# A change to a kernel

A Trainium2 kernel in Tile for eight cores. Each change is traced through the code before it is run; then its result is given, and at the end why.

## The inputs

From the reference program:

~~~python
kernel_name = 'mk_rec_standalone_d1_rec_r8_c9d8d2'
_drawn_inputs = setup_float32
def setup_float32(seed: int=0):
    np.random.seed(seed)
    _w = jnp.asarray
    def _rec_inputs():
        import jax
        import jax.numpy as jnp
        _rk = jax.random.key(0)
        r_x = -0.0002422 + 0.999987 * jax.random.normal(jax.random.fold_in(_rk, 1), (2048, 50, 32), jnp.float32)
        return r_x
    r_x = _rec_inputs()
    def _L0_rec_setup():
        import jax, jax.numpy as jnp
        import numpy as np
        B, N, D, T, HOPS = (2048, 50, 32, 2, 1)
        key = jax.random.key(0)
        ks = jax.random.split(key, 12)
        s = 0.05
        return {'x': jax.random.normal(ks[0], (B, N, D), jnp.float32), 'masker_param': jax.random.normal(ks[1], (T, N * D, N * N), jnp.float32) * s, 'masker_bias': jax.random.normal(ks[2], (T, N * N), jnp.float32) * s, 'weight': jax.random.normal(ks[3], (HOPS, D, D), jnp.float32) * s, 'w_ih': jax.random.normal(ks[4], (3 * D, D), jnp.float32) * s, 'w_hh': jax.random.normal(ks[5], (3 * D, D), jnp.float32) * s, 'b_ih': jax.random.normal(ks[6], (3 * D,), jnp.float32) * s, 'b_hh': jax.random.normal(ks[7], (3 * D,), jnp.float32) * s, 'bn_gamma': jnp.ones((T * N * D,), jnp.float32), 'bn_beta': jnp.zeros((T * N * D,), jnp.float32), 'ln_gamma': jnp.ones((T, N, D), jnp.float32), 'ln_beta': jnp.zeros((T, N, D), jnp.float32), 'attn_w': jax.random.normal(ks[8], (1, D), jnp.float32) * s, 'attn_b': jax.random.normal(ks[9], (1,), jnp.float32) * s}
    _L0_rec_all = _L0_rec_setup()
    _L0_rec_in = {k: v for k, v in _L0_rec_all.items() if k in ('masker_param', 'masker_bias', 'weight', 'w_ih', 'w_hh', 'b_ih', 'b_hh', 'bn_gamma', 'bn_beta', 'ln_gamma', 'ln_beta', 'attn_w', 'attn_b')}
    del _L0_rec_all
    return {'r_x': r_x, 'L0_rec_masker_param': _L0_rec_in['masker_param'], 'L0_rec_masker_bias': _L0_rec_in['masker_bias'], 'L0_rec_weight': _L0_rec_in['weight'], 'L0_rec_w_ih': _L0_rec_in['w_ih'], 'L0_rec_w_hh': _L0_rec_in['w_hh'], 'L0_rec_b_ih': _L0_rec_in['b_ih'], 'L0_rec_b_hh': _L0_rec_in['b_hh'], 'L0_rec_bn_gamma': _L0_rec_in['bn_gamma'], 'L0_rec_bn_beta': _L0_rec_in['bn_beta'], 'L0_rec_ln_gamma': _L0_rec_in['ln_gamma'], 'L0_rec_ln_beta': _L0_rec_in['ln_beta'], 'L0_rec_attn_w': _L0_rec_in['attn_w'], 'L0_rec_attn_b': _L0_rec_in['attn_b']}
def setup_float32(seed=0):
    import zlib
    import numpy as np
    out = dict(_drawn_inputs(seed))
    spreads = {'L0_rec_bn_gamma': (1.0, 0.2),
     'L0_rec_bn_beta': (0.0, 0.1),
     'L0_rec_ln_gamma': (1.0, 0.2),
     'L0_rec_ln_beta': (0.0, 0.1)}
    factors = {'L0_rec_masker_param': 4.958,
     'L0_rec_masker_bias': 8.0,
     'L0_rec_b_ih': 5.531,
     'L0_rec_b_hh': 5.806}
    for name, (base, spread) in spreads.items():
        noise = np.random.default_rng([zlib.crc32(name.encode()), seed]).standard_normal(out[name].shape)
        drawn = base * np.exp(spread * noise) if base else spread * noise
        out[name] = jnp.asarray(drawn.astype(out[name].dtype))
    for name, factor in factors.items():
        out[name] = (out[name] * factor).astype(out[name].dtype)
    return out
def setup_inputs():
    return {k: jnp.asarray(v).astype(jnp.bfloat16) for k, v in setup_float32(0).items()}
~~~

## The kernel

This version passes the check below.

~~~python
import numpy as np
import concourse.bass as bass
import concourse.tile as tile
from concourse import mybir
from concourse.masks import make_identity
F32 = mybir.dt.float32
BF = mybir.dt.bfloat16
AF = mybir.ActivationFunctionType
OP = mybir.AluOpType
AX = mybir.AxisListType
ET = mybir.EngineType
def input_shard_spec():
    return {"r_x": (("core_a", "core_b", "hbm"), None, None)}
def bcast(ap, axis, n):
    a = ap.unsqueeze(axis)
    shape = list(a.shape)
    shape[axis] = n
    return a.to_broadcast(shape)
def kernel(tc, ins, outs):
    nc = tc.nc
    with (
        tc.sbuf_pool(name="const", bufs=1) as cp,
        tc.sbuf_pool(name="wpool", bufs=3) as wpool,
        tc.sbuf_pool(name="work", bufs=3) as wk,
        tc.sbuf_pool(name="big", bufs=1) as bg,
        tc.psum_pool(name="psum", bufs=8) as pp,
        tc.manual_schedule(engines={ET.PE, ET.Pool, ET.Activation, ET.DVE}),
    ):
        body(nc, tc, ins, outs, cp, wpool, wk, bg, pp)
def body(nc, tc, ins, outs, cp, wpool, wk, bg, pp):
    out = outs[0]
    x = ins["r_x"]
    wp = ins["L0_rec_masker_param"]
    wb = ins["L0_rec_masker_bias"]
    NB, N, D, T = 256, 50, 32, 2
    ND = N * D
    NP = 25
    NL = 50
    GRP = [list(range(8))]
    PH = [(0, 20), (20, 36), (36, 50)]
    Y = bg.tile([128, 2, 2, 32, 50], BF, name="Y")
    Yf = Y[:].rearrange("p t h d n -> p (t h d n)")
    x_sb = Yf[:, 3200:6400].rearrange("p (h e) -> p h e", h=2)
    xr3 = x.rearrange("(p h) n d -> h p (n d)", h=2)
    nc.sync.dma_start(out=x_sb[:, 0, :], in_=xr3[0])
    wtiles = {}
    def load_w(Q, split=False):
        L0, L1 = 4 * Q, min(4 * Q + 4, NL)
        w = wpool.tile([128, 13, 400], BF, name="w")
        for t in range(T):
            a, b = max(L0, NP * t), min(L1, NP * t + NP)
            if a >= b:
                continue
            o = slice(100 * (a - L0), 100 * (b - L0))
            s = wp[t, :, 100 * (a - NP * t) : 100 * (b - NP * t)]
            nc.sync.dma_start(out=w[:, 0:6, o], in_=s[0:768, :].rearrange("(k p) f -> p k f", p=128))
            nc.sync.dma_start(out=w[:, 6:12, o], in_=s[768:1536, :].rearrange("(k p) f -> p k f", p=128))
            if split:
                nc.sync.dma_start(out=x_sb[:, 1, :], in_=xr3[1])
            nc.sync.dma_start(out=w[0:64, 12, o], in_=s[1536:1600, :])
            nc.sync.dma_start(
                out=w[64:65, 12, o], in_=wb[t : t + 1, 100 * (a - NP * t) : 100 * (b - NP * t)]
            )
        wtiles[Q] = w
    load_w(0, split=True)
    load_w(1)
    load_w(2)
    ident = cp.tile([128, 128], BF, name="ident")
    make_identity(nc, ident[:])
    wsm = cp.tile([96, 3, D], BF, name="wsm")
    nc.vector.memset(wsm[:], 0.0)
    nc.gpsimd.dma_start(out=wsm[0:96, 0, :], in_=ins["L0_rec_w_ih"][:, :])
    nc.gpsimd.dma_start(out=wsm[0:96, 1, :], in_=ins["L0_rec_w_hh"][:, :])
    nc.gpsimd.dma_start(out=wsm[0:32, 2, :], in_=ins["L0_rec_weight"][0, :, :])
    bb = cp.tile([3, 2, D], BF, name="bb")
    nc.gpsimd.dma_start(out=bb[:, 0, :], in_=ins["L0_rec_b_ih"].rearrange("(g d) -> g d", g=3))
    nc.gpsimd.dma_start(out=bb[:, 1, :], in_=ins["L0_rec_b_hh"].rearrange("(g d) -> g d", g=3))
    awr = cp.tile([1, 33], BF, name="awr")
    nc.gpsimd.dma_start(out=awr[:, 0:32], in_=ins["L0_rec_attn_w"][:, :])
    nc.gpsimd.dma_start(out=awr[:, 32:33], in_=ins["L0_rec_attn_b"].rearrange("(o d) -> o d", o=1))
    h_sb = bg.tile([128, NL, 128], BF, name="h_sb")
    nat = h_sb[0:50, 0:4, :].rearrange("p v (h e) -> p v h e", h=2)
    nc.gpsimd.dma_start(
        out=nat[:, 0, 0, :], in_=ins["L0_rec_bn_gamma"].rearrange("(l e) -> l e", e=64)
    )
    nc.gpsimd.dma_start(
        out=nat[:, 1, 0, :], in_=ins["L0_rec_bn_beta"].rearrange("(l e) -> l e", e=64)
    )
    lnp = [ins["L0_rec_ln_gamma"], ins["L0_rec_ln_beta"]]
    for k in range(2):
        nc.gpsimd.dma_start(
            out=nat[:, 2 + k, 0, :], in_=lnp[k].rearrange("t (p r) d -> (t p) (r d)", r=2)
        )
    xblk = bg.tile([128, 128, 2, 64], BF, name="xblk")
    xbz = xblk[:].rearrange("p b s e -> p (b s e)").bitcast(F32)
    nc.gpsimd.memset(xbz[:, 0:4096], 0.0)
    zero = cp.tile([128, 1], F32, name="zero")
    nc.vector.memset(zero[:], 0.0)
    nc.scalar.copy(xbz[:, 4096:8192].unsqueeze(1), bcast(zero[:], 2, 4096))
    CL = cp.tile([100, 2, 2, 2, 32], BF, name="CL")
    nc.vector.memset(CL[:], 0.0)
    onh = cp.tile([100, 2], BF, name="onh")
    xn = x.rearrange("(p h) n d -> h n p d", h=2)
    def load_xb(h, r):
        with nc.allow_non_contiguous_dma(reason="64 B rows of x"):
            nc.sync.dma_start(
                out=xblk[64 * r : 64 * r + 50, :, 1 - h, 32 * r : 32 * r + 32], in_=xn[h]
            )
    def load_cl():
        for k in range(2):
            for h in range(2):
                nc.sync.dma_start(
                    out=CL[50 * h : 50 * h + 50, :, h, k, :], in_=lnp[k].rearrange("t n d -> n t d")
                )
    load_xb(0, 0)
    adjb = []
    for s in range(3):
        a = bg.tile([128, 2, 8, 64], BF, name=f"adj{s}")
        nc.vector.memset(a[:, :, :, 50:64], 0.0)
        adjb.append(a)
    xT = bg.tile([128, 13, 2, 128], BF, name="xT")
    nc.vector.memset(xT[64:128, 12, :, :], 0.0)
    nc.vector.memset(xT[64:65, 12, :, :], 1.0)
    def x_trans(h):
        for g in range(0, 13, 4):
            n = min(4, 13 - g)
            pt = pp.tile([128, 8, 128], BF, name="ps")
            for s in range(n):
                kt = g + s
                w = 128 if kt < 12 else 64
                nc.tensor.transpose(pt[0:w, s, :], x_sb[:, h, kt * 128 : kt * 128 + w], ident[:])
            if g == 12:
                nc.vector.tensor_copy(xT[0:64, 12, h, :], pt[0:64, 0, :])
            else:
                nc.vector.tensor_copy(xT[:, g : g + n, h, :], pt[:, 0:n, :])
    def warm(n):
        pt = pp.tile([128, 8, 128], BF, name="ps")
        for s in range(n):
            nc.tensor.transpose(pt[:, s % 8, :], ident[:], ident[:])
    warm(22)
    x_trans(0)
    warm(18)
    adjT = bg.tile([128, NL, 2, 128], BF, name="adjT")
    GA = [bg.tile([128, NL, 128], BF, name=f"GA{i}") for i in range(2)]
    xG = bg.tile([128, 28, 128], BF, name="xG")
    def main(Q, h, mid=None, midk=6):
        npr = min(4, NL - 4 * Q)
        nn, nw = 2 * npr, 100 * npr
        w = wtiles[Q]
        ps = pp.tile([128, 512], F32, name="ps")
        for kt in range(13):
            K = 128 if kt < 12 else 65
            nc.tensor.matmul(
                ps[:, 0:nw], lhsT=xT[0:K, kt, h, :], rhs=w[0:K, kt, 0:nw],
                start=(kt == 0), stop=(kt == 12),
            )
            if kt == midk and mid is not None:
                mid()
        a = adjb[Q % 3]
        nc.scalar.activation(
            a[:, h, 0:nn, 0:50], ps[:, 0:nw].rearrange("p (n m) -> p n m", m=50), AF.Relu
        )
    nrs = {}
    def norm(Q, split=0, steps=(0, 1, 2, 3)):
        npr = min(4, NL - 4 * Q)
        nn = 2 * npr
        a = adjb[Q % 3]
        if (Q, split) not in nrs:
            nrs[Q, split] = wk.tile([128, 2, 8], F32, name="rs")
        hs = slice(split - 1, split) if split else slice(0, 2)
        r = nrs[Q, split][:, hs, 0:nn]
        if 0 in steps:
            nc.vector.tensor_reduce(out=r, in_=a[:, hs, 0:nn, 0:50], axis=AX.X, op=OP.add)
        if 1 in steps:
            nc.vector.tensor_scalar(r, r, 1e-6, None, op0=OP.add)
        if 2 in steps:
            nc.vector.reciprocal(r, r)
        if 3 in steps:
            for h in range(hs.start, hs.stop):
                eng = nc.vector if split else nc.gpsimd
                eng.tensor_tensor(
                    a[:, h, 0:nn, 0:50], a[:, h, 0:nn, 0:50], bcast(nrs[Q, split][:, h, 0:nn], 2, 50), op=OP.mult
                )
    def trans(Q):
        npr = min(4, NL - 4 * Q)
        a = adjb[Q % 3]
        pt = pp.tile([128, 8, 128], BF, name="ps")
        for s in range(npr):
            for h in range(2):
                nc.tensor.transpose(
                    pt[:, 2 * s + h, :], a[:, h, 2 * s : 2 * s + 2, :].rearrange("p a m -> p (a m)"),
                    ident[:],
                )
        nc.vector.tensor_copy(
            adjT[:, 4 * Q : 4 * Q + npr].rearrange("p l h b -> p (l h) b"), pt[:, 0 : 2 * npr, :]
        )
    def agg(ph, b0, nb, eng="b"):
        L0, L1 = PH[ph]
        n2 = 2 * (L1 - L0)
        ps = pp.tile([128, 512], F32, name="ps")
        for i in range(nb):
            nc.tensor.matmul(
                ps[:, i * n2 : i * n2 + n2],
                lhsT=xblk[:, b0 + i].rearrange("p s e -> p (s e)"),
                rhs=adjT[:, L0:L1, :, b0 + i], start=True, stop=True,
            )
        pv = ps[:, 0 : nb * n2].rearrange("p (b l h) -> p l h b", b=nb, h=2)
        e1 = nc.scalar.copy if eng == "a" else nc.vector.tensor_copy
        e0 = nc.vector.tensor_copy if eng == "v" else nc.scalar.copy
        e1(GA[1][0:64, L0:L1, b0 : b0 + nb], pv[0:64, :, 1, :])
        e0(GA[0][64:128, L0:L1, b0 : b0 + nb], pv[64:128, :, 0, :])
    stt = [cp.tile([128, 2, b - a], F32, name=f"stt{i}") for i, (a, b) in enumerate(PH)]
    gst = {}
    gn = {}
    bst = [cp.tile([128, b - a, 6], F32, name=f"bst{i}") for i, (a, b) in enumerate(PH)]
    def ginfo(Q):
        L0 = 4 * Q
        npr = min(4, NL - L0)
        ph = [i for i, (a, b) in enumerate(PH) if a <= L0 < b][0]
        p0 = L0 if L0 < 25 else L0 - 25
        return L0, L0 + npr, npr, npr * 128, ph, L0 - PH[ph][0], p0
    def gPE(Q):
        L0, L1, npr, e, ph, lo, p0 = ginfo(Q)
        pg = [pp.tile([128, 512], F32, name="ps") for _ in range(3)]
        for g in (0, 2, 1):
            for s in range(2):
                nc.tensor.matmul(
                    pg[g][64 * s : 64 * s + 64, 0:e], lhsT=WS[:, s, g, :], rhs=GA[s][:, L0:L1, :],
                    start=True, stop=True,
                )
        gst[Q] = (pg, [wk.tile([128, 512], BF, name=f"{c}_") for c in "rzp"])
    def gR(Q):
        e = ginfo(Q)[3]
        pg, (r_, z_, p_) = gst[Q]
        nc.scalar.activation(r_[:, 0:e], pg[0][:, 0:e], AF.Sigmoid, bias=bias[:, 0:1])
    def gP(Q):
        e = ginfo(Q)[3]
        pg, (r_, z_, p_) = gst[Q]
        nc.scalar.activation(p_[:, 0:e], pg[2][:, 0:e], AF.Identity, bias=bias[:, 2:3])
    def gM(Q):
        e = ginfo(Q)[3]
        pg, (r_, z_, p_) = gst[Q]
        nc.vector.tensor_mul(r_[:, 0:e], p_[:, 0:e], r_[:, 0:e])
    def gF(Q):
        e = ginfo(Q)[3]
        pg, (r_, z_, p_) = gst[Q]
        nc.vector.scalar_tensor_tensor(
            r_[:, 0:e], in0=pg[2][:, 0:e], scalar=bias[:, 2:3], in1=r_[:, 0:e], op0=OP.add, op1=OP.mult
        )
    def gZ(Q):
        e = ginfo(Q)[3]
        pg, (r_, z_, p_) = gst[Q]
        nc.scalar.activation(z_[:, 0:e], pg[1][:, 0:e], AF.Sigmoid, bias=bias[:, 1:2])
    def gA(Q):
        gPE(Q)
        gR(Q)
        gP(Q)
        gM(Q)
        gZ(Q)
    def gT(Q):
        e = ginfo(Q)[3]
        pg, (r_, z_, p_) = gst[Q]
        n_ = wk.tile([128, 512], BF, name="n_")
        nc.scalar.activation(n_[:, 0:e], r_[:, 0:e], AF.Tanh)
        gn[Q] = n_
    def gD(Q, steps=(0, 1, 2), eng=None, cols=None):
        eng = nc.vector if eng is None else eng
        L0, L1, npr, e, ph, lo, p0 = ginfo(Q)
        n_ = gn[Q]
        z_, p_ = gst[Q][1][1:]
        c0_, c1_ = (0, npr) if cols is None else cols
        f = slice(c0_ * 128, c1_ * 128)
        xv = xG[:, p0 + c0_ : p0 + c1_, :].rearrange("p l b -> p (l b)")
        hv = h_sb[:, L0 + c0_ : L0 + c1_, :].rearrange("p l b -> p (l b)")
        for k in steps:
            if k == 0:
                eng.tensor_tensor(p_[:, f], xv, n_[:, f], op=OP.subtract)
            elif k == 1:
                eng.tensor_tensor(p_[:, f], z_[:, f], p_[:, f], op=OP.mult)
            else:
                eng.tensor_tensor(hv, n_[:, f], p_[:, f], op=OP.add)
    def gB(Q):
        gT(Q)
        gD(Q)
    def gC(Q, cols=None):
        L0, L1, npr, e, ph, lo, p0 = ginfo(Q)
        for j in range(npr) if cols is None else cols:
            nc.vector.bn_stats(out=bst[ph][:, lo + j, :], in_=h_sb[:, L0 + j, :])
    def fin(ph):
        n = PH[ph][1] - PH[ph][0]
        bv = bst[ph][:].rearrange("p l (e k) -> p (l e) k", e=2)
        tq = cp.tile([128, n, 2], F32, name=f"tq{ph}")
        tqv = tq[:].rearrange("p l e -> p (l e)")
        nc.vector.tensor_mul(tqv, bv[:, :, 1], bv[:, :, 1])
        nc.vector.tensor_tensor(stt[ph][:, 0, :], bst[ph][:, :, 1], bst[ph][:, :, 4], op=OP.add)
        nc.vector.scalar_tensor_tensor(tqv, in0=bv[:, :, 2], scalar=1.0 / 64, in1=tqv, op0=OP.mult, op1=OP.add)
        nc.vector.tensor_tensor(stt[ph][:, 1, :], tq[:, :, 0], tq[:, :, 1], op=OP.add)
    ab_ = {}
    cs = {}
    mhalf = cp.tile([128, 20], F32, name="mhalf")
    nc.vector.memset(mhalf[:], -0.5)
    def bn_exchange(ph):
        nc2 = 2 * (PH[ph][1] - PH[ph][0])
        stall = cp.tile([128, 8, nc2], F32, name=f"stall{ph}")
        with tc.collective(replica_groups=GRP, shared_outs=[stall[:]], sems=1) as cc:
            (recv,) = cc.sems
            cc.remote_dma_broadcast_einops(
                stall[:], stt[ph][:].rearrange("p a b -> p (a b)"), remote_sem=recv,
                repeat="R p f -> S p R f",
            )
            cc.wait_inc(recv, 16, acquire=[stall[:]])
        ab_[ph] = stall
    def bn_sum(ph):
        n = PH[ph][1] - PH[ph][0]
        sg = cp.tile([128, 2 * n], F32, name=f"sg{ph}")
        nc.vector.tensor_reduce(
            out=sg[:], in_=ab_[ph][:].rearrange("p r f -> p f r"), axis=AX.X, op=OP.add
        )
        ab_[ph] = sg
    def bn_coef(ph, root=True, fill=()):
        fill = list(fill)
        def gap():
            if fill:
                exe([fill.pop(0)])
        L0, L1 = PH[ph]
        n = L1 - L0
        sg = ab_[ph]
        pf = pp.tile([128, 512], F32, name="ps")
        nc.tensor.matmul(pf[:, 0 : 2 * n], lhsT=Ff[:], rhs=sg[:], start=True, stop=True)
        nmean = cp.tile([128, n], F32, name=f"mean{ph}")
        gap()
        nc.vector.tensor_scalar_mul(nmean[:], pf[:, 0:n], -1.0 / 32)
        gap()
        m2 = cp.tile([128, n], F32, name=f"m2{ph}")
        nc.vector.tensor_mul(m2[:], nmean[:], nmean[:])
        gap()
        var = cp.tile([128, n], F32, name=f"var{ph}")
        nc.vector.scalar_tensor_tensor(
            var[:], in0=pf[:, n : 2 * n], scalar=1.0 / 32, in1=m2[:], op0=OP.mult, op1=OP.subtract
        )
        gap()
        nc.vector.tensor_scalar(var[:], var[:], 0.0, 1e-5, op0=OP.max, op1=OP.add)
        a_ = cp.tile([128, n], F32, name=f"a{ph}")
        ab_[ph] = (a_, nmean, var)
        if root:
            bn_sqrt(ph)
        nc.vector.tensor_mul(nmean[:], nmean[:], prm[:, 0, L0:L1])
    def bn_sqrt(ph):
        a_, nmean, var = ab_[ph]
        n = PH[ph][1] - PH[ph][0]
        if ph > 0:
            nc.scalar.activation(var[:], var[:], AF.Sqrt)
        else:
            nc.gpsimd.tensor_tensor(a_[:], var[:], mhalf[:, 0:n], op=OP.pow)
    def bn_coef2(ph, steps=(0, 1, 2, 3)):
        L0, L1 = PH[ph]
        n = L1 - L0
        a_, nmean, var = ab_[ph]
        if 0 in steps:
            if ph > 0:
                nc.vector.reciprocal(a_[:], var[:])
        if ph not in cs:
            cs[ph] = cp.tile([128, n], F32, name=f"c{ph}")
        c_ = cs[ph]
        if 1 in steps:
            nc.vector.tensor_mul(c_[:], a_[:], nmean[:])
        if 2 in steps:
            nc.vector.tensor_mul(a_[:], a_[:], prm[:, 0, L0:L1])
        if 3 in steps:
            nc.vector.tensor_add(c_[:], prm[:, 1, L0:L1], c_[:])
            ab_[ph] = (a_, c_)
    later = []
    S = cp.tile([128, NL, 8], F32, name="S")
    XE = ["p", "ppppppaaaaavvvvv", "vapvapvvapvvap"]
    def xprep(ph, lo, hi, only="vap"):
        L0 = PH[ph][0]
        a_, c_ = ab_[ph]
        for L in range(lo, hi):
            k = L - L0
            e = XE[ph][k % len(XE[ph])]
            if e not in only:
                continue
            if e == "a":
                nc.scalar.activation(
                    h_sb[:, L, :], h_sb[:, L, :], AF.Identity, scale=a_[:, k : k + 1], bias=c_[:, k : k + 1]
                )
            else:
                eng = nc.gpsimd if e == "p" else nc.vector
                eng.tensor_scalar(
                    h_sb[:, L, :], h_sb[:, L, :], a_[:, k : k + 1], c_[:, k : k + 1], op0=OP.mult, op1=OP.add
                )
    def qprep(eng, lo, hi):
        eng.tensor_mul(adjT[:, lo:hi, 0, :], h_sb[:, lo:hi, :], h_sb[:, lo:hi, :])
    def yprep(ph, lo, hi):
        xprep(ph, lo, hi)
        qprep(nc.gpsimd if ph == 0 else nc.vector, lo, hi)
    zt = {}
    def y_mm(lo, hi):
        ps = pp.tile([128, 512], F32, name="ps")
        pv = ps[:, 0 : (hi - lo) * 136].rearrange("p (l e) -> p l e", e=136)
        zt[lo] = pv
        for j in range(hi - lo):
            nc.tensor.matmul(pv[:, j, 0:134], lhsT=h_sb[:, lo + j, :], rhs=DG[:, lo + j, :], start=True, stop=True)
            nc.tensor.matmul(pv[:, j, 134:136], lhsT=adjT[:, lo + j, 0, :], rhs=m2b[:], start=True, stop=True)
    def y_s(lo, hi):
        nc.vector.tensor_copy(S[:, lo:hi, :], zt[lo][:, :, 128:136])
    def y_e(lo, hi):
        t, p0 = lo // 25, lo % 25
        nc.scalar.copy(
            Y[:, t, :, :, 2 * p0 : 2 * p0 + 2 * (hi - lo)].rearrange("p h d (l r) -> p l (h d) r", r=2),
            zt[lo][:, :, 0:128].rearrange("p l (e r) -> p l e r", r=2),
        )
    def ystage_split(cuts):
        tiles = []
        for lo, hi in cuts:
            ps = pp.tile([128, 512], F32, name="ps")
            pv = ps[:, 0 : (hi - lo) * 136].rearrange("p (l e) -> p l e", e=136)
            tiles.append(pv)
            for j in range(hi - lo):
                nc.tensor.matmul(
                    pv[:, j, 0:134], lhsT=h_sb[:, lo + j, :], rhs=DG[:, lo + j, :], start=True, stop=True
                )
        for (lo, hi), pv in zip(cuts, tiles):
            for j in range(hi - lo):
                nc.tensor.matmul(
                    pv[:, j, 134:136], lhsT=adjT[:, lo + j, 0, :], rhs=m2b[:], start=True, stop=True
                )
            nc.vector.tensor_copy(S[:, lo:hi, :], pv[:, :, 128:136])
        for (lo, hi), pv in zip(cuts, tiles):
            zt[lo] = pv
            if lo >= 42:
                continue
            t, p0 = lo // 25, lo % 25
            nc.scalar.copy(
                Y[:, t, :, :, 2 * p0 : 2 * p0 + 2 * (hi - lo)].rearrange("p h d (l r) -> p l (h d) r", r=2),
                pv[:, :, 0:128].rearrange("p l (e r) -> p l e r", r=2),
            )
    def ystage(ph, lo, hi, order="s"):
        n = hi - lo
        t, p0 = lo // 25, lo % 25
        q_ = adjT[:, lo:hi, 0, :]
        ps = pp.tile([128, 512], F32, name="ps")
        pv = ps[:, 0 : n * 136].rearrange("p (l e) -> p l e", e=136)
        for j in range(n):
            nc.tensor.matmul(pv[:, j, 0:134], lhsT=h_sb[:, lo + j, :], rhs=DG[:, lo + j, :], start=True, stop=True)
            nc.tensor.matmul(pv[:, j, 134:136], lhsT=q_[:, j, :], rhs=m2b[:], start=True, stop=True)
        if order in "sn":
            nc.vector.tensor_copy(S[:, lo:hi, :], pv[:, :, 128:136])
        if order == "n":
            later.append((lo, hi, pv))
            return
        nc.scalar.copy(
            Y[:, t, :, :, 2 * p0 : 2 * p0 + 2 * n].rearrange("p h d (l r) -> p l (h d) r", r=2),
            pv[:, :, 0:128].rearrange("p l (e r) -> p l e r", r=2),
        )
        if order == "y":
            nc.vector.tensor_copy(S[:, lo:hi, :], pv[:, :, 128:136])
    def y_later():
        for lo, hi, pv in later:
            t, p0 = lo // 25, lo % 25
            nc.scalar.copy(
                Y[:, t, :, :, 2 * p0 : 2 * p0 + 2 * (hi - lo)].rearrange("p h d (l r) -> p l (h d) r", r=2),
                pv[:, :, 0:128].rearrange("p l (e r) -> p l e r", r=2),
            )
        later.clear()
    main(0, 0, mid=lambda: x_trans(1), midk=10)
    main(0, 1)
    norm(0)
    identf = cp.tile([128, 128], F32, name="identf")
    nc.vector.tensor_copy(identf[:], ident[:])
    Ff = cp.tile([128, 128], F32, name="Ff")
    for h in range(2):
        nc.vector.tensor_add(Ff[:, 64 * h : 64 * h + 64], identf[:, 0:64], identf[:, 64:128])
    m4 = cp.tile([128, 4], F32, name="m4")
    nc.vector.tensor_reduce(
        out=m4[:], in_=ident[:].rearrange("p (q d) -> p q d", q=4), axis=AX.X, op=OP.add
    )
    on1 = cp.tile([100, 2], F32, name="on1")
    nc.vector.tensor_reduce(out=on1[:, 0:1], in_=ident[0:100, 0:50], axis=AX.X, op=OP.add)
    nc.vector.tensor_reduce(out=on1[:, 1:2], in_=ident[0:100, 50:100], axis=AX.X, op=OP.add)
    nc.vector.tensor_copy(onh[:], on1[:])
    m2b = cp.tile([128, 2], BF, name="m2b")
    nc.vector.tensor_copy(m2b[:, 0:1], m4[:, 0:1])
    nc.vector.tensor_add(m2b[:, 0:1], m4[:, 0:1], m4[:, 1:2])
    nc.vector.tensor_add(m2b[:, 1:2], m4[:, 2:3], m4[:, 3:4])
    ones_f = cp.tile([128, 128], BF, name="ones_f")
    nc.vector.memset(ones_f[:], 1.0)
    xg_s = Yf[:, 0:3200].rearrange("b (p h e) -> b p h e", p=25, h=2)
    nc.gpsimd.tensor_copy(
        xg_s.rearrange("b p h e -> b h p e"), x_sb.rearrange("b h (p e) -> b h p e", e=64)
    )
    main(1, 0)
    bsum = cp.tile([3, 4, D], F32, name="bsum")
    bs1 = cp.tile([3, D], F32, name="bs1")
    nc.vector.tensor_add(bs1[:], bb[:, 0, :], bb[:, 1, :])
    nc.vector.tensor_copy(bsum[:], bcast(bs1[:], 1, 4))
    awq = cp.tile([1, 4, D], BF, name="awq")
    nc.vector.tensor_copy(awq[:], bcast(awr[:, 0:32], 1, 4))
    natr = h_sb[0:50, 4:8, :].rearrange("p v (h e) -> p v h e", h=2)
    nc.vector.tensor_copy(natr, bcast(nat[:, :, 0, :], 2, 2))
    whr = cp.tile([96, 4, D], BF, name="whr")
    nc.vector.tensor_copy(whr[:], bcast(wsm[0:96, 1, :], 1, 4))
    whh = cp.tile([128, 96], BF, name="whh")
    wihT = cp.tile([32, 96], BF, name="wihT")
    wT = cp.tile([32, 4, 32], BF, name="wT")
    def prep_t():
        pt = pp.tile([128, 8, 128], BF, name="ps")
        nc.tensor.transpose(pt[:, 0, 0:96], whr[:].rearrange("p r d -> p (r d)"), ident[0:96, 0:96])
        nc.tensor.transpose(pt[0:32, 1, 0:96], wsm[0:96, 0, :], ident[0:96, 0:96])
        nc.tensor.transpose(pt[0:32, 2, 0:32], wsm[0:32, 2, :], ident[0:32, 0:32])
        nc.vector.tensor_copy(whh[:], pt[:, 0, 0:96])
        nc.vector.tensor_copy(wihT[:], pt[0:32, 1, 0:96])
        nc.vector.tensor_copy(wT[:], bcast(pt[0:32, 2, 0:32], 1, 4))
    main(1, 1, mid=prep_t, midk=8)
    norm(1)
    pw = pp.tile([128, 512], F32, name="ps")
    nc.tensor.matmul(pw[:, 0:96], lhsT=wT[:].rearrange("p r d -> p (r d)"), rhs=wihT[:], start=True, stop=True)
    nc.tensor.matmul(
        pw[:, 96:99], lhsT=bsum[:].rearrange("p r d -> p (r d)"), rhs=identf[0:3, 0:3], start=True, stop=True
    )
    nc.tensor.matmul(
        pw[:, 99:100], lhsT=awq[:].rearrange("p r d -> p (r d)"), rhs=ones_f[0:1, 0:1], start=True, stop=True
    )
    nc.tensor.matmul(pw[:, 100:101], lhsT=ones_f[0:1, :], rhs=awr[:, 32:33], start=True, stop=True)
    wgi = cp.tile([128, 96], BF, name="wgi")
    nc.vector.tensor_copy(wgi[:], pw[:, 0:96])
    bias = cp.tile([128, 5], F32, name="bias")
    nc.vector.tensor_copy(bias[:], pw[:, 96:101])
    pt = pp.tile([128, 8, 128], BF, name="ps")
    for v in range(4):
        nc.tensor.transpose(pt[:, v, 0:50], natr[:, v].rearrange("p h e -> p (h e)"), ident[0:50, 0:50])
    prm = cp.tile([128, 4, 50], F32, name="prm")
    nc.vector.tensor_copy(prm[:], pt[:, 0:4, 0:50])
    WS = cp.tile([128, 2, 3, 64], BF, name="WS")
    nc.vector.memset(WS[:], 0.0)
    for s in range(2):
        for r in range(4):
            src = whh if (r < 2) == (s == 0) else wgi
            nc.gpsimd.tensor_copy(
                WS[32 * r : 32 * r + 32, s, :, 32 * (r % 2) : 32 * (r % 2) + 32],
                src[32 * r : 32 * r + 32, :].rearrange("p (g d) -> p g d", g=3),
            )
    load_w(3)
    load_xb(0, 1)
    trans(0)
    lga = cp.tile([128, 50], F32, name="lga")
    nc.vector.tensor_scalar_mul(lga[:], prm[:, 2, :], bias[:, 3:4])
    lba = cp.tile([128, 50], F32, name="lba")
    nc.vector.tensor_scalar_mul(lba[:], prm[:, 3, :], bias[:, 3:4])
    identp = cp.tile([128, 128], BF, name="identp")
    nc.gpsimd.tensor_copy(
        identp[:].rearrange("p (h d r) -> p h d r", h=2, r=2),
        ident[:].rearrange("p (h r d) -> p h d r", h=2, r=2),
    )
    DG = cp.tile([128, 50, 134], BF, name="DG")
    km = cp.tile([64, 2, 50, 2], BF, name="km")
    nc.vector.tensor_tensor(km[:, 0], bcast(lga[0:64, :], 2, 2), bcast(m4[0:64, 0:2], 1, 50), op=OP.mult)
    nc.vector.tensor_tensor(km[:, 1], bcast(lba[0:64, :], 2, 2), bcast(m4[0:64, 0:2], 1, 50), op=OP.mult)
    def xg_trans(g):
        n = min(8, 25 - g)
        pt = pp.tile([128, 8, 128], BF, name="ps")
        for s in range(n):
            nc.tensor.transpose(pt[:, s, :], xg_s[:, g + s].rearrange("b h e -> b (h e)"), ident[:])
        nc.scalar.copy(xG[:, g : g + n, :], pt[:, 0:n, :])
    main(2, 0)
    xg_trans(0)
    xg_trans(8)
    main(2, 1)
    norm(2)
    load_w(4)
    load_xb(1, 0)
    xg_trans(16)
    xg_trans(24)
    trans(1)
    nc.gpsimd.tensor_copy(xG[:, 25:28, :], xG[:, 0:3, :])
    def ga_copy(s, t):
        o = slice(64 * s, 64 * s + 64)
        nc.gpsimd.tensor_copy(GA[s][o, 25 * t : 25 * t + 25, :], xG[o, 0:25, :])
    dgl = list(range(0, 50, 10))
    def dg_piece():
        if dgl:
            l = dgl.pop(0)
            nc.gpsimd.tensor_tensor(
                DG[:, l : l + 10, 0:128], bcast(identp[:], 1, 10), bcast(prm[:, 2, l : l + 10], 2, 128), op=OP.mult
            )
    ga_copy(0, 0)
    main(3, 0)
    pk = pp.tile([128, 512], F32, name="ps")
    nc.tensor.matmul(
        pk[:, 0:200], lhsT=ones_f[0:64, :], rhs=km[:].rearrange("p k l r -> p (k l r)"), start=True, stop=True
    )
    k2 = cp.tile([128, 2, 50], F32, name="k2")
    k3 = cp.tile([128, 2, 50], F32, name="k3")
    nc.vector.tensor_copy(k2[:].rearrange("p t n -> p (t n)"), pk[:, 0:100])
    nc.vector.tensor_scalar(k3[:].rearrange("p t n -> p (t n)"), pk[:, 100:200], bias[:, 4:5], None, op0=OP.add)
    main(3, 1)
    norm(3)
    ga_copy(1, 0)
    load_w(5)
    load_xb(1, 1)
    trans(2)
    nc.vector.tensor_tensor(
        DG[:, :, 128:132], bcast(lga[:], 2, 4), bcast(m4[:], 1, 50), op=OP.mult
    )
    nc.vector.tensor_copy(DG[:, :, 132:134], bcast(m2b[:], 1, 50))
    main(4, 0)
    main(4, 1)
    norm(4)
    dg_piece()
    load_w(6)
    load_cl()
    trans(3)
    side = []
    def run_side(n):
        for _ in range(n):
            if side:
                side.pop(0)()
    def agg_jobs(ph, nb, engs="b"):
        return [
            lambda b0=b0, e=engs[i % len(engs)]: agg(ph, b0, min(nb, 128 - b0), e)
            for i, b0 in enumerate(range(0, 128, nb))
        ]
    def flush():
        while side:
            side.pop(0)()
    def y_jobs(ph):
        lo, hi = PH[ph]
        cuts = [(l, min(l + 3, e)) for b, e in ((lo, min(hi, 25)), (max(lo, 25), hi)) for l in range(b, e, 3)]
        prep = [lambda a=a, b=b: yprep(ph, a, b) for a, b in cuts]
        post = [lambda a=a, b=b: ystage(ph, a, b, "s") for a, b in cuts]
        return prep, post
    def run(jobs):
        for j in jobs:
            j()
    pr0, po0 = y_jobs(0)
    po1 = y_jobs(1)[1]
    pr1 = [lambda: xprep(1, 20, 36)]
    qr1 = [lambda a=a: qprep(nc.vector, a, a + 8) for a in (20, 28)]
    pr2, po2 = y_jobs(2)
    def exe(jobs):
        for j in jobs:
            if isinstance(j, list):
                run(j)
            elif isinstance(j, tuple):
                j[0](*j[1:])
            else:
                j()
    def half(Q, h, *jobs, mid=None):
        main(Q, h, mid=None if mid is None else lambda: exe(mid))
        if h == 1:
            if Q < 12:
                norm(Q)
            if Q + 2 < 13:
                load_w(Q + 2)
        exe(jobs)
    aj = agg_jobs(0, 12)
    half(5, 0, dg_piece)
    half(5, 1, aj[0:3], dg_piece, mid=[(trans, 4)])
    half(6, 0, aj[6:9], dg_piece, mid=aj[3:6])
    half(6, 1, (gA, 0), dg_piece, mid=[aj[9:], (trans, 5)])
    half(7, 0, (gB, 0), (gA, 1))
    half(7, 1, (gB, 1), (gC, 0), (gA, 2), mid=[(trans, 6)])
    half(8, 0, (gB, 2), (gC, 1), (gA, 3), (ga_copy, 0, 1))
    half(8, 1, (gB, 3), (gA, 4), mid=[(trans, 7)])
    half(9, 0, (gC, 2), (gB, 4), (gC, 3), (ga_copy, 1, 1))
    half(9, 1, (gC, 4), (fin, 0), (bn_exchange, 0), mid=[(trans, 8)])
    aj = agg_jobs(1, 16)
    half(10, 0, aj[3:6], mid=aj[0:3])
    half(10, 1, (gA, 5), (bn_coef, 0), mid=[aj[6:], (trans, 9), (bn_sum, 0)])
    sqd = cp.tile([128, 1], F32, name="sqd")
    c0 = [(l, min(l + 3, 20)) for l in range(0, 20, 3)]
    c0 = [(l, min(l + 3, 20)) for l in range(0, 20, 3)]
    def sqa(lo, hi):
        nc.scalar.activation(adjT[:, lo:hi, 0, :], h_sb[:, lo:hi, :], AF.Square)
    half(11, 0, (gB, 5), (gA, 6), (bn_coef2, 0), (xprep, 0, 0, 5))
    half(11, 1, (gB, 6), (gC, 5), (gA, 7), mid=[(trans, 10)])
    c1 = [(20, 23), (23, 25), (25, 28), (28, 31), (31, 34), (34, 36)]
    half(12, 0, (sqa, 0, 5), (norm, 12, 1, (0,)), (gT, 7), (gPE, 8), (xprep, 0, 5, 12))
    half(12, 1, (norm, 12, 1, (1,)), (norm, 12, 2, (0,)), (norm, 12, 1, (2,)), (norm, 12, 2, (1,)),
         (norm, 12, 1, (3,)), (norm, 12, 2, (2, 3)), (xprep, 0, 12, 20), mid=[(trans, 11)])
    for lo, hi in ((5, 9), (9, 12), (12, 16), (16, 20)):
        qprep(nc.gpsimd, lo, hi)
    warm(16)
    gR(8)
    gP(8)
    gM(8)
    trans(12)
    warm(6)
    gZ(8)
    gT(8)
    gD(7)
    aj = agg_jobs(2, 16, "aavavava")
    run(aj[0:7])
    gD(8, (0,))
    run(aj[7:])
    warm(6)
    gD(8, (1, 2))
    gPE(9)
    gPE(10)
    gR(9)
    gC(6)
    gF(9)
    gZ(9)
    gR(10)
    gT(9)
    gC(7)
    gF(10)
    gC(8)
    gD(9, (0, 1), eng=nc.gpsimd)
    fin(1)
    bn_exchange(1)
    gD(9, (2,), eng=nc.gpsimd)
    gZ(10)
    gT(10)
    gPE(11)
    gPE(12)
    gR(11)
    gP(11)
    gZ(11)
    gD(10, (0,))
    gM(11)
    gD(10, (1, 2))
    gT(11)
    gR(12)
    gP(12)
    gD(11, eng=nc.gpsimd, cols=(1, 4))
    bn_sum(1)
    gC(9, (0, 1))
    gM(12)
    gC(9, (2, 3))
    gZ(12)
    gT(12)
    nc.scalar.activation(sqd[:], ones_f[:, 0:1], AF.Sqrt)
    gD(12, eng=nc.gpsimd)
    bn_coef(1, fill=[(gC, 10, (0,)), (gC, 10, (1,)), (gC, 10, (2,)), (gC, 10, (3,))])
    gD(11, cols=(0, 1))
    for c in c0:
        y_mm(*c)
        y_e(*c)
    bn_coef2(1, (0,))
    gC(11, (0,))
    bn_coef2(1, (1, 2))
    gC(11, (1,))
    bn_coef2(1, (3,))
    xprep(1, 20, 22, "p")
    gC(11, (2, 3))
    gC(12)
    fin(2)
    bn_exchange(2)
    xprep(1, 22, 36, "pa")
    xprep(1, 20, 36, "v")
    bn_sum(2)
    sqa(20, 28)
    qprep(nc.gpsimd, 28, 32)
    warm(30)
    bn_coef(2, fill=[lambda: [y_s(*c) for c in c0[0:4]], (y_s, *c0[4]), (y_s, *c0[5]), (y_s, *c0[6])])
    sqa(32, 36)
    for c in c1:
        y_mm(*c)
    bn_coef2(2)
    y_s(*c1[0])
    y_e(*c1[0])
    y_s(*c1[1])
    y_e(*c1[1])
    xprep(2, 36, 50)
    for c in c1[2:]:
        y_s(*c)
    qprep(nc.vector, 36, 41)
    qprep(nc.vector, 41, 46)
    sqa(46, 50)
    y_e(*c1[2])
    for c in c1[3:]:
        y_e(*c)
    ystage_split([(36, 39), (39, 42), (42, 45), (45, 48), (48, 50)])
    warm(44)
    s12 = cp.tile([128, 2, 2], F32, name="s12")
    nc.vector.tensor_reduce(
        out=s12[:].rearrange("p k h -> p (k h)"), in_=S[:, :, 4:8].rearrange("p l k -> p k l"), axis=AX.X, op=OP.add
    )
    nlmu = cp.tile([128, 2], F32, name="nlmu")
    nc.vector.tensor_scalar_mul(nlmu[:], s12[:, 0, :], -1.0 / (T * ND))
    lm2 = cp.tile([128, 2], F32, name="lm2")
    nc.vector.tensor_mul(lm2[:], nlmu[:], nlmu[:])
    lvar = cp.tile([128, 2], F32, name="lvar")
    nc.vector.scalar_tensor_tensor(
        lvar[:], in0=s12[:, 1, :], scalar=1.0 / (T * ND), in1=lm2[:], op0=OP.mult, op1=OP.subtract
    )
    nc.vector.tensor_scalar(lvar[:], lvar[:], 0.0, 1e-5, op0=OP.max, op1=OP.add)
    lrs = cp.tile([128, 2], F32, name="lrs")
    lsd = cp.tile([128, 2], F32, name="lsd")
    nc.scalar.activation(lsd[:], lvar[:], AF.Sqrt)
    nc.scalar.activation(sqd[:], ones_f[:, 0:1], AF.Exp)
    y_e(42, 45)
    sc = cp.tile([128, 2, 2, 50], F32, name="sc")
    for h in range(2):
        nc.vector.scalar_tensor_tensor(
            sc[:, :, h, :].rearrange("p t (l r) -> p t l r", r=2),
            in0=k2[:].rearrange("p t (l r) -> p t l r", r=2), scalar=nlmu[:, h : h + 1],
            in1=S[:, :, 2 * h : 2 * h + 2].rearrange("p (t l) r -> p t l r", t=2), op0=OP.mult, op1=OP.add,
        )
    nc.vector.reciprocal(lrs[:], lsd[:])
    for h in range(2):
        nc.vector.scalar_tensor_tensor(
            sc[:, :, h, :], in0=sc[:, :, h, :], scalar=lrs[:, h : h + 1], in1=k3[:], op0=OP.mult, op1=OP.add
        )
    mx = cp.tile([128, 2, 2], F32, name="mx")
    nc.vector.tensor_reduce(out=mx[:], in_=sc[:], axis=AX.X, op=OP.max)
    nc.vector.tensor_tensor(sc[:], sc[:], bcast(mx[:], 3, 50), op=OP.subtract)
    ew = cp.tile([128, 2, 2, 50], BF, name="ew")
    nc.scalar.activation(ew[:], sc[:], AF.Exp)
    y_e(45, 48)
    y_e(48, 50)
    def p_mul(eng, n0, n1):
        yv = Y[:, :, :, :, n0:n1].rearrange("p t h d n -> p (t h) d n")
        ev = ew[:, :, :, n0:n1].rearrange("p t h n -> p (t h) n")
        eng.tensor_tensor(yv, yv, bcast(ev, 2, 32), op=OP.mult)
    def p_acc(n0, n1, first=False, last=False):
        for n in range(n0, n1):
            nc.tensor.matmul(
                acc[:, 0:128], lhsT=ident[:], rhs=Y[:, :, :, :, n].rearrange("p t h d -> p (t h d)"),
                start=(first and n == n0), stop=(last and n == n1 - 1),
            )
    acc = pp.tile([128, 512], F32, name="ps")
    pt = pp.tile([128, 8, 128], BF, name="ps")
    for t in range(T):
        nc.tensor.transpose(pt[0:100, t, :], ew[:, t].rearrange("p h n -> p (h n)"), ident[:])
    eT = cp.tile([100, 2, 128], BF, name="eT")
    nc.scalar.copy(eT[:], pt[0:100, 0:2, :])
    p_mul(nc.gpsimd, 0, 7)
    p_mul(nc.gpsimd, 7, 12)
    p_mul(nc.vector, 12, 18)
    p_acc(12, 18, first=True)
    pb = pp.tile([128, 512], F32, name="ps")
    for t in range(T):
        nc.tensor.matmul(
            pb[:, 128 * t : 128 * t + 128], lhsT=eT[:, t, :],
            rhs=CL[:, t].rearrange("p h k d -> p (h k d)"), start=True, stop=True,
        )
        nc.tensor.matmul(pb[:, 256 + 2 * t : 258 + 2 * t], lhsT=eT[:, t, :], rhs=onh[:], start=True, stop=True)
    pbv = pb[:, 0:256].rearrange("p (t h k d) -> p t h k d", t=2, h=2, k=2)
    gk = cp.tile([128, 2, 2, 2, 32], BF, name="gk")
    for h in range(2):
        nc.scalar.activation(gk[:, 0, :, h, :], pbv[:, :, h, 0, :], AF.Identity, scale=nlmu[:, h : h + 1])
        nc.scalar.activation(gk[:, 1, :, h, :], pbv[:, :, h, 1, :], AF.Identity, scale=lsd[:, h : h + 1])
    kk = cp.tile([128, 2, 2], F32, name="kk")
    for lo, hi in ((18, 28), (28, 38)):
        p_mul(nc.vector, lo, hi)
        p_acc(lo, hi)
    for k in range(2):
        nc.tensor.matmul(
            acc[:, 0:128], lhsT=ident[:], rhs=gk[:, k].rearrange("p t h d -> p (t h d)"), start=False, stop=False
        )
    p_mul(nc.vector, 38, 50)
    p_acc(0, 7)
    nc.vector.tensor_tensor(
        Y[:, :, :, :, 38:44].rearrange("p t h d n -> p (t h) d n"),
        Y[:, :, :, :, 38:44].rearrange("p t h d n -> p (t h) d n"),
        Y[:, :, :, :, 44:50].rearrange("p t h d n -> p (t h) d n"), op=OP.add,
    )
    p_acc(7, 12)
    p_acc(38, 44, last=True)
    nc.vector.reciprocal(kk[:].rearrange("p t h -> p (t h)"), pb[:, 256:260])
    nc.vector.tensor_tensor(kk[:], kk[:], bcast(lrs[:], 1, 2), op=OP.mult)
    fo = cp.tile([128, 2, 2, 32], BF, name="fo")
    nc.vector.tensor_tensor(
        fo[:].rearrange("p h t d -> p t h d"), acc[:, 0:128].rearrange("p (t h d) -> p t h d", t=2, h=2),
        bcast(kk[:], 3, 32), op=OP.mult,
    )
    oall = cp.tile([128, 8, 128], BF, name="oall")
    with tc.collective(replica_groups=GRP, shared_outs=[oall[:]], sems=1) as cc:
        (recv,) = cc.sems
        cc.remote_dma_broadcast_einops(
            oall[:], fo[:].rearrange("p h t d -> p (h t d)"), remote_sem=recv,
            repeat="R p f -> S p R f",
        )
        cc.wait_inc(recv, 16, acquire=[oall[:]])
    nc.sync.dma_start(
        out=out.rearrange("(r p h) f -> p r h f", r=8, h=2),
        in_=oall[:].rearrange("p r (h f) -> p r h f", h=2),
    )
~~~

## The check

Each version is built for the chip and then run in the instruction-level simulator with its race detector on. The run must end, and the outputs must be finite and agree with the reference within bounds. A version can fail by a data race, a semaphore race, a deadlock, NaN or inf, wrong values, a read of memory that it has not written, or a refusal by the build. The simulator fills memory that was never written with NaN and refuses most reads of bytes that still belong to an earlier tile. Tile gives a tile its slot at its first write; tiles of one tag take their slots in the order in which the code first writes them, while other ready work may be reordered; a deadlock over slots is found when the kernel is built.

## Change 1, to the kernel above

~~~diff
--- before.py
+++ after.py
@@ -286,15 +286,16 @@
         L0, L1, npr, e, ph, lo, p0 = ginfo(Q)
         for j in range(npr) if cols is None else cols:
             nc.vector.bn_stats(out=bst[ph][:, lo + j, :], in_=h_sb[:, L0 + j, :])
-    def fin(ph):
+    def fin(ph, eng=None):
+        eng = nc.vector if eng is None else eng
         n = PH[ph][1] - PH[ph][0]
         bv = bst[ph][:].rearrange("p l (e k) -> p (l e) k", e=2)
         tq = cp.tile([128, n, 2], F32, name=f"tq{ph}")
         tqv = tq[:].rearrange("p l e -> p (l e)")
-        nc.vector.tensor_mul(tqv, bv[:, :, 1], bv[:, :, 1])
-        nc.vector.tensor_tensor(stt[ph][:, 0, :], bst[ph][:, :, 1], bst[ph][:, :, 4], op=OP.add)
-        nc.vector.scalar_tensor_tensor(tqv, in0=bv[:, :, 2], scalar=1.0 / 64, in1=tqv, op0=OP.mult, op1=OP.add)
-        nc.vector.tensor_tensor(stt[ph][:, 1, :], tq[:, :, 0], tq[:, :, 1], op=OP.add)
+        eng.tensor_mul(tqv, bv[:, :, 1], bv[:, :, 1])
+        eng.tensor_tensor(stt[ph][:, 0, :], bst[ph][:, :, 1], bst[ph][:, :, 4], op=OP.add)
+        eng.scalar_tensor_tensor(tqv, in0=bv[:, :, 2], scalar=1.0 / 64, in1=tqv, op0=OP.mult, op1=OP.add)
+        eng.tensor_tensor(stt[ph][:, 1, :], tq[:, :, 0], tq[:, :, 1], op=OP.add)
     ab_ = {}
     cs = {}
     mhalf = cp.tile([128, 20], F32, name="mhalf")
@@ -371,7 +372,7 @@
             ab_[ph] = (a_, c_)
     later = []
     S = cp.tile([128, NL, 8], F32, name="S")
-    XE = ["p", "ppppppaaaaavvvvv", "vapvapvvapvvap"]
+    XE = ["p", "ppppppaaaaavvvvv", "vapvvapvpvvapv"]
     def xprep(ph, lo, hi, only="vap"):
         L0 = PH[ph][0]
         a_, c_ = ab_[ph]
@@ -707,7 +708,7 @@
     gF(10)
     gC(8)
     gD(9, (0, 1), eng=nc.gpsimd)
-    fin(1)
+    fin(1, eng=nc.gpsimd)
     bn_exchange(1)
     gD(9, (2,), eng=nc.gpsimd)
     gZ(10)
@@ -723,7 +724,7 @@
     gT(11)
     gR(12)
     gP(12)
-    gD(11, eng=nc.gpsimd, cols=(1, 4))
+    gD(11, eng=nc.gpsimd, cols=(2, 4))
     bn_sum(1)
     gC(9, (0, 1))
     gM(12)
@@ -733,7 +734,7 @@
     nc.scalar.activation(sqd[:], ones_f[:, 0:1], AF.Sqrt)
     gD(12, eng=nc.gpsimd)
     bn_coef(1, fill=[(gC, 10, (0,)), (gC, 10, (1,)), (gC, 10, (2,)), (gC, 10, (3,))])
-    gD(11, cols=(0, 1))
+    gD(11, cols=(0, 2))
     for c in c0:
         y_mm(*c)
         y_e(*c)
@@ -758,17 +759,14 @@
     for c in c1:
         y_mm(*c)
     bn_coef2(2)
-    y_s(*c1[0])
-    y_e(*c1[0])
-    y_s(*c1[1])
-    y_e(*c1[1])
+    for c in c1[0:3]:
+        y_e(*c)
     xprep(2, 36, 50)
-    for c in c1[2:]:
+    for c in c1:
         y_s(*c)
     qprep(nc.vector, 36, 41)
     qprep(nc.vector, 41, 46)
     sqa(46, 50)
-    y_e(*c1[2])
     for c in c1[3:]:
         y_e(*c)
     ystage_split([(36, 39), (39, 42), (42, 45), (45, 48), (48, 50)])
~~~

### Trace

1. Hunks in order.
 - `fin(ph, eng=None)`: four ops on `bst[ph]`, `tq{ph}`, `stt[ph]` now go through `eng`, with DVE as the default.
 - `XE[2]`: a new 14-letter engine assignment for `xprep(2, ...)` over `h_sb` columns 36..49.
 - `fin(1, eng=nc.gpsimd)`: phase 1 statistics move to Pool.
 - `gD(11, eng=nc.gpsimd, cols=(2, 4))` and `gD(11, cols=(0, 2))`: column 1 of group 11 moves from Pool to DVE. Tiles `p_`, `z_`, `n_`, `xG`, `h_sb[:, 45]`.
 - The tail of `c1`: `y_e` for `c1[0:3]` goes ahead of `xprep(2)`, and every `y_s` of `c1` goes after it. PSUM tag `ps`, tiles `S` and `Y`.

2. `fin(1)` operands on Pool. `n` = 36-20 = 16. `bv` is `bst[1]` [128,16,6] seen as [128,32,3]; the ops read `bv[:, :, 1]` and `bv[:, :, 2]` (fp32, step 3), and `bst[1][:, :, 1]` and `[:, :, 4]` (step 6). `tq1` is [128,16,2] and `stt[1]` is [128,2,16]. All come from `cp`, which is `sbuf_pool`, so the rule that GpSimd cannot touch PSUM (the Trainium skill, PSUM page) is kept. Every AP starts at partition 0 and steps along the row.
 Is each op one that Pool takes? `tensor_mul` on Pool is already issued by `qprep(nc.gpsimd, 5, 9)`, and `tensor_tensor` by `gD`. `scalar_tensor_tensor` on Pool is new: no other line puts it there. Its operands are plain fp32 SBUF with an immediate scalar `1.0 / 64`, `mult` then `add`. The Trainium skill does not say that GpSimd refuses it, nor that it accepts it. This stays open as a build risk.

3. Who writes what `fin(1)` reads? `bst[1]` rows lo..lo+3 come from `gC(5)` (rows 0..3), `gC(6)` (4..7), `gC(7)` (8..11) and `gC(8)` (12..15), all `nc.vector.bn_stats`. `gC(5)` is in `half(11, 1, ...)`; `gC(6)`, `gC(7)` and `gC(8)` are printed before `fin(1, eng=nc.gpsimd)`. All 16 rows exist, and the DVE-to-Pool edge is a tracked RAW on one tile, for which Tile emits the semaphore.
 Pool to Pool: `tqv` is written by the first op and read by the third, then `tq` by the fourth. The GPSIMD page warns that consecutive Pool instructions do not order the cores against each other; here each partition of `tq1` is read by the core that owns and wrote it, and Tile tracks the dependency besides. The third op writes `tqv` over its own `in1` at identical addresses, element by element. Closed.

4. Does `bn_exchange(1)` still see finished data? It broadcasts `stt[1][:]`; its last writers are now the second and fourth Pool ops instead of DVE. The source name is unchanged, and the wait follows the writing engine. `cc.wait_inc(recv, 16, acquire=[stall[:]])`, the `sems=1` semaphore and the `stall1` tile are untouched, so no increment changes.

5. Can Pool now block in a cycle? On Pool, `gD(9,(0,1))` comes first, then the four ops of `fin(1)`, and `gD(9,(2,))` after `bn_exchange(1)`. `fin(1)` waits for `gC(8)` on DVE. DVE before that holds `gD(8)`, `gC(6)`, `gF(9)`, `gC(7)`, `gF(10)`, `gC(8)`; `gD(8)` is on `nc.vector`. `gF(9)` and `gF(10)` need PE and ACT results. None needs `gD(9,...)`. The remaining earlier Pool work is `qprep(nc.gpsimd, ...)` over 5..19, which waits on phase 0 `xprep` only. No cycle.

6. `XE[2]` = "vapvvapvpvvapv". Letters by k: 0 v, 1 a, 2 p, 3 v, 4 v, 5 a, 6 p, 7 v, 8 p, 9 v, 10 v, 11 a, 12 p, 13 v: fourteen, matching columns 36..49. `xprep(2, 36, 50)` uses the default `only="vap"`, so no column is skipped or done twice. The split is 7 v, 3 a, 4 p. All arms compute a*h+c with `a_[:, k]` and `c_[:, k]`; `bn_coef2(2)` has set `ab_[2] = (a_, c_)` before. Readers are `qprep(nc.vector, 36, 41)`, `(41, 46)`, `sqa(46, 50)` and the matmuls of `ystage_split`, printed later; they wait for columns 38, 42, 44 and 48 from Pool, and those Pool ops wait for `a_`/`c_`. Closed.

7. Group 11: L0 = 44, npr = 4, p0 = 19. Pool handles c0_=2, c1_=4: `f` = 256..512, `xG` 21..22, `h_sb` 46, 47. DVE handles 0..2: `f` = 0..256, `xG` 19, 20, `h_sb` 44, 45. The union is exactly 44..47. Is column 45 read before it is written? `gC(11, (1,))` comes after `bn_coef2(1, (1, 2))`, itself after `gD(11, cols=(0, 2))`. `gC(11, (2, 3))` reads 46 and 47 from Pool. Good.
 Slots: `gD(11, cols=(0, 2))` reads `gn[11]`, `z_`, `p_` late, as did the former (0,1) call. `wk` has `bufs=3`; the last tiles of tags `r_`, `z_`, `p_` come from `gPE(12)` and the last `n_` from `gT(12)`, so nothing after group 12 claims group 11's slots. Closed.

8. PSUM tag `ps`, 8 slots of one bank. `y_mm` over `c0` holds seven: (0,3)...(18,20). `warm(30)` takes the eighth, then `pf` of `bn_coef(2)`. Its four gaps run `y_s` for `c0[0:4]`, then `c0[4]`, `[5]`, `[6]`; the list has exactly four entries. The `y_e` of `c0` precede. So all seven free, and `y_mm` over `c1` takes six more. None of this changed.
 Then `ystage_split` writes five tiles. With `pf` released, two slots are free at once; the remaining three need three `c1` tiles released, which needs both `y_s` and `y_e` of those. All six of each are printed before `ystage_split`. Does any wait for the split? ACT: `y_e` c1[0..2], the `xprep` "a" columns, `sqa(46,50)`, `y_e` c1[3..5], then the split's copies. DVE: "v" columns, `y_s` c1[0..5], two `qprep`, then the split's `S` copies. None needs a split result. No slot cycle.

9. Bank conflict between ACT and DVE on one `c1` tile? The PSUM page says even two reads from different engines collide. Tile serializes same-bank pairs of two engines in a tensor, by program order. For c1[0..2], `y_e` is now first, so `y_s` on DVE waits for ACT; for c1[3..5], `y_s` is first and ACT waits for DVE. Cross cycle test: ACT reaches `y_e(c1[2])` without DVE's later `y_s`, needing only PE. ACT's "a" columns need `bn_coef2(2)`, earlier on DVE. DVE's `y_s(c1[0])` then needs an already passed `y_e`. ACT's `y_e(c1[3])` needs `y_s(c1[3])`, whose predecessors on DVE need only the first three `y_e`. Acyclic.

10. Coverage. `y_e` was c1[0], c1[1], c1[2], c1[3:]; it is now c1[0:3] and c1[3:], once each. `y_s` now covers all of `c1`, once each. `S[:, 20:36]` is complete before `s12` reads `S`. `Y` regions for pairs 20..35 do not overlap one another, and `x_sb`/`xg_s` in that storage were last read long before. `zt[36]` and later keys are set only in the split.

11. Weighing: all data ordering, slot and index questions close. The riskiest new access is `eng.scalar_tensor_tensor(tqv, ...)` on Pool; its operands are SBUF fp32 of matching shape from partition 0, and no stated rule forbids it, though none states support either. The reordered PSUM reads are covered by the acyclic order of step 9. Forecast: a pass, with a build refusal of that one Pool instruction as the main residual risk.

Verdict before the run: it passes the check (chance of passing: 80 in 100).

### Result

The version was refused by the build.

~~~text
ValueError: I-1860: Engine Pool is invalid for TensorScalarPtr instruction. Must be DVE. A scalar_tensor_tensor runs only on the Vector engine (DVE), and the compiler refuses the program. Use nc.vector.scalar_tensor_tensor
~~~

## Trying a fix

Step 2 left this open: `scalar_tensor_tensor` is refused on engine Pool as I-1860 (TensorScalarPtr). `fin(1, eng=nc.gpsimd)` sets it off through `eng`. That one operation must run on `nc.vector`; the other three can stay on Pool. Every other printed `scalar_tensor_tensor` already uses `nc.vector`.

~~~diff
--- before.py
+++ after.py
@@ -295,5 +295,5 @@
         eng.tensor_mul(tqv, bv[:, :, 1], bv[:, :, 1])
         eng.tensor_tensor(stt[ph][:, 0, :], bst[ph][:, :, 1], bst[ph][:, :, 4], op=OP.add)
-        eng.scalar_tensor_tensor(tqv, in0=bv[:, :, 2], scalar=1.0 / 64, in1=tqv, op0=OP.mult, op1=OP.add)
+        nc.vector.scalar_tensor_tensor(tqv, in0=bv[:, :, 2], scalar=1.0 / 64, in1=tqv, op0=OP.mult, op1=OP.add)
         eng.tensor_tensor(stt[ph][:, 1, :], tq[:, :, 0], tq[:, :, 1], op=OP.add)
     ab_ = {}
~~~

Pool keeps three of the four operations of `fin(1)`, and the refused one is on its only legal engine. The new chain is Pool, DVE, Pool over `tq1`. DVE waits for the square behind `gD(9, (0, 1))`, whose inputs come from earlier ACT and DVE work, so no cycle forms, and Tile orders the accesses. The slot count of `ps` is unchanged. The main remaining risk is a fault in the reordered tail that the refusal hid. Chance of passing: 90 in 100.

The patched version passed the check.

The run confirms that `scalar_tensor_tensor` on Pool was the one refusal; the patched version passed the check and was not run on a chip. It cures the fault for the check. It gives up the part of the change that put this operation on Pool, so `fin(1)` now goes from Pool to DVE and back. No other printed place needs the mend. No run tested the other hunks alone.

## Why change 1 failed

The rule that decides the case comes from the build's message: a `scalar_tensor_tensor` runs only on the Vector engine. Before the change `fin` named `nc.vector` in each of its four statements, so no call could move one elsewhere. `fin(0)` and `fin(2)` still take the default `nc.vector`; the phase 1 call alone issued the refused form on Pool.

On a chip. The build refuses this version, so no program exists and nothing reaches a chip.

The trace in hindsight. Step 2 saw the open question; the faulty judgement is the weighing in step 11. Step 2 noted that `scalar_tensor_tensor` on Pool "is new: no other line puts it there" and wrote "This stays open as a build risk". Step 11 then let "no stated rule forbids it" carry the forecast to a pass. The implied assumption was that SBUF fp32 operands make an elementwise form legal on any engine with SBUF access.

The printed code gave a hint, not proof: every `scalar_tensor_tensor` in the passing kernel is on `nc.vector`, while Pool receives `tensor_tensor`, `tensor_mul`, `tensor_scalar`, copies and memsets. The VectorE page of the Trainium skill also lists `scalar_tensor_tensor` among the instructions whose start partitions the back end compares.

Step 5 is too narrow in one sentence: `qprep` is not the only other earlier Pool work, since `xprep(0, ...)`, the `norm` multiplies and `ga_copy` are there too. It also waits on more than `xprep`, because it overwrites `adjT` columns that the phase 0 `agg` matmuls read. All of that is issued earlier and needs nothing from `fin(1)`, so the finding of no cycle holds. It holds for the patched version too: the third operation waits on DVE for the Pool multiply, which needs no later DVE work. The slot count of step 8 and the column counts of steps 6 and 7 hold as well.

To carry over. When a helper's engine becomes a parameter and a call passes `nc.gpsimd`, check each instruction form in the helper against that engine: `scalar_tensor_tensor` builds only on the Vector engine, so it must stay on `nc.vector` while the other operations follow the parameter.
